# A change to a kernel

A Trainium2 kernel in raw Bass. Each change is traced through the code before it is run; then its result is given, and at the end why.

## The inputs

The reference program's inputs, by name, type and shape:

~~~text
x: float32 [16, 224, 512]
ctx_1024: float32 [16, 750, 512]
L0_xattn_Wq: float32 [512, 512]
L0_xattn_bq: float32 [512]
L0_xattn_Wk: float32 [512, 512]
L0_xattn_bk: float32 [512]
L0_xattn_Wv: float32 [512, 512]
L0_xattn_bv: float32 [512]
L0_xattn_Wo: float32 [512, 512]
L0_xattn_bo: float32 [512]
L0_ffn_w_gate: float32 [1408, 512]
L0_ffn_w_up: float32 [1408, 512]
L0_ffn_w_down: float32 [512, 1408]
~~~

## The kernel

This version passes the check below. Parts that the changes do not touch are left out, as marked.

~~~python
import concourse.bass as bass
from concourse import mybir
from contextlib import ExitStack
F32 = mybir.dt.float32
F32R = mybir.dt.float32r
U32 = mybir.dt.uint32
ALU = mybir.AluOpType
ACT = mybir.ActivationFunctionType
AX = mybir.AxisListType
P = 128
D = 512
KC = D // P
DK = 32
HG = P // DK
NG = D // P
SQ = 224
QH = SQ // 2
SK = 750
KT = 6
KW = SK // KT
SKP = (KT - 1) * KW + P + 1
KSPLIT = (0, 376, SK)
SHIFT = 3 * DK
MT = HG * SQ // P
STK = SHIFT + MT
F = 1408
FC = F // P
CH = (0, 512, 1024, F)
BLK = 16
RAWS = 4
EARLY_TILES = 16
LATE_RAWS = 5
OPERANDS = 6 * KC * D + 2 * KC * SKP + 2 * KC * SQ
EARLY = 2 * 2 * KC * P
LATE = 2 * FC - EARLY_TILES
GATE_UP = [(n, i) for lo in (0, 4, 8) for n in (0, 1) for i in range(lo, min(lo + 4, FC))]
EPS = 1e-5
PASSES = ((0, 0), (0, 1), (1, 0))
EXP_MASK = 0x7F800000
TIE_DOWN = 1.0 - 2.0 ** -22
ROUND = 1.5 * 2.0 ** 22
QSTEPS = 9
def reached(engine, sem, count):
    if not isinstance(count, int) or count > 0:
        engine.wait_ge(sem, count)
FFN_SLOTS = (0, 1, 3)
PROJECTIONS = ("k", "q", "v", "xt", "out", "first_turn")
PLACES = (
# ... lines 49 to 149 left out
def attend_units(g):
    at = PLACES[g % NG]
    return [(place, (kind, g, p)) for kind, places in (("pv", "pv"),) for p, place in enumerate(at[places])]
def slot_units(g, first, last):
    at = PLACES[g]
    placed = [(float(i), ("score", g, i // 4, i % 4)) for i in range(12)]
    def add(where, *units):
        places = where if isinstance(where, tuple) else (where,)
        placed.extend(zip(places, units))
# ... lines 159 to 214 left out
        g, at = (2, 1.5 + 1.25 * j) if j < 8 else (3, 0.3 + 1.3 * (j - 8))
# ... lines 216 to 224 left out
        g, at = (2, 6.2 + 1.2 * s) if s < 5 else (3, 0.4 + 1.2 * (s - 5))
# ... lines 226 to 228 left out
def batch_units(first, last):
    return [u for g in range(NG) for u in slot_units(g, first, last)]
SPLIT_ORDER = (1, 0, 2, 3)
def start_units():
    units = [("load_x", 0), ("load_biases", 0), ("load_w", 1), ("load_w", 0)]
# ... lines 234 to 248 left out
LAST_UNITS = last_units()
END_UNITS = [unit for place, unit in sorted(attend_units(NG - 1), key=lambda item: item[0]) if place >= 12]
END_UNITS += [("ffn_store", 2), ("inverse", 3, 0), ("inverse", 3, 1), ("heads", 3), ("heads_hi", 3), ("sum_lo", 3), ("out", 0, 0), ("out", 0, 1)]
END_UNITS += [("store_x1", 0, 0), ("store_x1", 0, 1), ("ffn_regroup", 2)]
def attention(nc, ctx, dram, ident, ln_consts, x1, ffn_raw, ffn_quant, ffn_squares, batches, region, ctx_raw, early, gate_up, xqt, fs):
    def sb(name, shape, dt=F32):
        return ctx.enter_context(nc.sbuf_tensor(name, shape, dt))
    def bank(name):
        return ctx.enter_context(nc.psum_tensor(name, [P, 512], F32))
    def sem(name):
        return ctx.enter_context(nc.semaphore(name))
    taken = [0, 0]
    def take(whole, rows, cols):
        n = 0 if whole is region else 1
        at = taken[n]
        taken[n] += rows * cols
        flat = whole[:, at:at + rows * cols]
        return flat if rows == 1 else flat.rearrange("p (r c) -> p r c", r=rows)
    w_hi_lo = [[take(region, KC, D) for h in range(2)] for n in range(3)]
    w_hi_lo.append([sb(f"wo_{h}", [P, KC, D], F32R) for h in ("hi", "lo")])
    W_K, W_Q, W_V, W_O = range(4)
# ... lines 270 to 294 left out
    res = sb("res", [QH, 2, D])
# ... lines 296 to 336 left out
    x1_done = sem("x1_done")
# ... lines 338 to 340 left out
    x1_stored = fs["x1_stored"]
# ... lines 342 to 364 left out
    STACK_DMAS = 5 * HG
    def index_of(unit, b):
        kind = unit[0]
        if kind == "v":
            return ((b + unit[1]) * 2 + unit[2]) * KT + unit[3]
        per = {"score": 12, "max": 2 * MT, "shift": 1, "k": 2, "q": 1, "pv": 3, "sum": 1}
        if kind in per:
            place = unit[2] * 4 + unit[3] if kind == "score" else unit[2] if len(unit) > 2 else 0
            return (b * NG + unit[1]) * per[kind] + place
        return (b + unit[1]) * {"xt": 2, "out": 2, "ctx": KC}[kind] + unit[2]
    def count(b, *unit):
        return index_of(unit, b) + 1
    def stack_count(b, t):
        return (b * (NG // 2) + t // 2 + 1) * 16 * STACK_DMAS
    def low_count(b, t):
        return (b * NG + t + 1) * 16 * HG
    def freed(engine, unit, b):
        kind = unit[0]
        if kind == "first_turn":
            engine.wait_ge(fs["x_lo"], unit[1] + 1)
            return
        done = {"k": lo_done["k"], "q": lo_done["q"], "xt": lo_done["xt"], "v": v_copied, "out": x1_done,
                "max": max_reduced, "shift": shift_copied}[kind]
        reached(engine, done, count(b, *unit))
    def phases(engine, body):
        body(0, start_units(), [None, None], [None] * 3)
        v_end = [("v", 0, 0, KT - 2), ("v", 0, 0, KT - 1)]
        m_end = [("max", 0, 2 * MT - 2), ("max", 0, 2 * MT - 1), ("shift", 0, 0)]
        body(0, batch_units(True, False), [("k", 1, 1), ("v", 0, 0, KT - 1)], list(m_end))
        for b in range(1, batches - 1):
            body(b, batch_units(False, False), list(v_end), list(m_end))
        body(batches - 1, batch_units(False, True), list(v_end), list(m_end))
        w_last = [u for u in batch_units(False, True) if u[0] in PROJECTIONS][-2:]
        body(batches - 1, END_UNITS, w_last, [None] * 3)
# ... lines 399 to 796 left out
        def body(b, units, proj_last, max_last):
            for u in units:
                kind, t = u[0], u[1]
                if kind == "norm":
                    n = 2 * (b + t) + u[2]
                    pool.wait_ge(var_done, n + 1)
                    nc.gpsimd.tensor_tensor(rstd[:, u[2]:u[2] + 1], mean_var[:, u[2], 1:2], ln_consts[0:QH, 1:2],
                                            ALU.add).then_inc(pow_steps, 1)
                    pool.wait_ge(pow_steps, 2 * n + 1)
                    nc.gpsimd.tensor_tensor(rstd[:, u[2]:u[2] + 1], rstd[:, u[2]:u[2] + 1], ln_consts[0:QH, 0:1],
                                            ALU.pow).then_inc(pow_steps, 1)
                elif kind == "first_norm":
                    pool.wait_ge(fs["ln_steps"], 2 * t + 2)
                    nc.gpsimd.tensor_tensor(first_rstd[:, t:t + 1], first_mean_var[:, t, 1:2], ln_consts[:, 1:2],
                                            ALU.add).then_inc(fs["pow_steps"], 1)
                    pool.wait_ge(fs["pow_steps"], 2 * t + 1)
                    nc.gpsimd.tensor_tensor(first_rstd[:, t:t + 1], first_rstd[:, t:t + 1], ln_consts[:, 0:1],
                                            ALU.pow).then_inc(fs["pow_steps"], 1)
                elif kind == "add_bias":
                    reached(pool, res_loaded, 16 * (b + t + 1))
                    if b + t == 0:
                        pool.wait_ge(bo_loaded, 16)
                    for h in range(2):
                        nc.gpsimd.tensor_tensor(res[:, h, :], res[:, h, :], bo_rows[:, :], ALU.add)\
                            .then_inc(bias_added, 1)
# ... lines 822 to 824 left out
        for part in ctx_part:
# ... lines 826 to 832 left out
    def _(sp):
        def share_of(weights, m, b):
            return weights[m][:, b * share:(b + 1) * share]
        heads_of = [slice(j * DK, (j + 1) * DK) for j in range(HG)]
        def rows(tensor, b, h=None):
            view = tensor.rearrange("b (h p) d -> b p h d", h=2)
            if h is None:
                return view[bass.ds(b, 1), :, :, :].rearrange("b p h d -> (b p) h d")
            return view[bass.ds(b, 1), :, h, :].rearrange("b p d -> (b p) d")
        def body(b, units, proj_last, max_last):
            for u in units:
# ... lines 844 to 879 left out
                elif kind == "first_load":
                    sp.wait_ge(made["xt"], 2 * batches)
                    sp.wait_ge(x1_stored, 64)
                    sp.dma_start(xn_whole[:, t, :], x1.rearrange("b s d -> (b s) d").rearrange("(n p) d -> n p d", p=P)[
                        bass.ds(t, 1), :, :].rearrange("a p d -> (a p) d")).then_inc(fs["x_loaded"][t], 16)
                elif kind == "turn_load":
                    if t < 2:
                        sp.wait_ge(regrouped[t], 16 * HG * FC)
                    n, i = GATE_UP[t]
                    reached(sp, turn_lo, t - RAWS + 1)
# ... lines 890 to 901 left out
                elif kind == "store_x1":
                    reached(sp, x1_done, count(b, "out", t, u[2]))
                    sp.dma_start(rows(x1, b + t, u[2]), res[:, u[2], :]).then_inc(x1_stored, 16)
                elif kind == "stack_low":
                    par = t % 2
# ... lines 907 to 925 left out
        phases(sp, body)
def by_quarter(ap):
    return ap.rearrange("p (g c j) -> p c g j", g=HG, c=KC)
def in_quarters(ap):
    return ap.rearrange("p c (g j) -> p c g j", g=HG)
def quantize_step(nc, n, x, a, out, work, scales):
    width = x.shape[1]
    nb = width // BLK
    amax, scale, inv = (s[:, 0:nb] for s in scales)
    power, t = (w[:, 0:width] for w in work)
    def blocks(ap):
        return ap.rearrange("p (n k) -> p n k", k=BLK)
    def spread(ap):
        return ap.unsqueeze(2).to_broadcast([P, nb, BLK])
    dve = nc.vector
    if n == 1:
        return dve.tensor_reduce(amax, blocks(x), AX.X, ALU.max, apply_absolute_value=True)
    if n == 2:
        return dve.tensor_scalar(scale, amax, 1.0 / 6.0, 1e-12, ALU.mult, ALU.max)
    if n == 3:
        return dve.reciprocal(inv, scale)
    if n == 4:
        return dve.scalar_tensor_tensor(blocks(a), blocks(x), TIE_DOWN, spread(inv), ALU.mult, ALU.mult)
    if n == 5:
        return dve.tensor_scalar(power.bitcast(U32), a.bitcast(U32), EXP_MASK, None, ALU.bitwise_and)
    if n == 6:
        return dve.tensor_scalar(power, power, 1.0, None, ALU.max)
    if n == 7:
        return dve.scalar_tensor_tensor(t, power, ROUND, a, ALU.mult, ALU.add)
    if n == 8:
        return dve.scalar_tensor_tensor(t, power, -ROUND, t, ALU.mult, ALU.add)
    return dve.tensor_tensor(blocks(out), blocks(t), spread(scale), ALU.mult)
def period_units(n, first=None, left=None):
    def has(k):
        return (first is None or first + k >= 0) and (left is None or k < left)
    def quant(*steps):
        return [("quant", n, s, has(-1), has(2)) for s in steps if has(-1) or has(2)]
    def when(k, *units):
        return list(units) if has(k) else []
    return [*when(3, ("load", n + 3)), *when(0, ("gate_up", n, 0)), *quant(1, 2),
            *when(-3, ("store", n - 3)), *quant(3, 4), *when(-1, ("load_res", n - 1)),
            *when(1, ("turn_x", n + 1)), *when(-2, ("turn_h", n - 2, 0, has(1))),
            *when(3, ("norm", n + 3)), *when(0, ("hidden", n, 0), ("gate_up", n, 1)),
            *quant(5), *when(1, ("turn_x_lo", n + 1)), *quant(6), *when(-2, ("turn_h_lo", n - 2, 0)),
            *when(-2, ("turn_h", n - 2, 1, has(1)), ("down", n - 2, 0), ("turn_h", n - 2, 2, has(1))),
            *quant(7), *when(0, ("hidden", n, 1)), *when(-2, ("turn_h_lo", n - 2, 1)),
            *when(3, ("normalize", n + 3)), *when(0, ("gate_up", n, 2)), *quant(8),
            *when(-2, ("turn_h_lo", n - 2, 2)),  *when(0, ("hidden", n, 2)),
            *when(-2, ("down", n - 2, 1), ("down", n - 2, 2)), *quant(9)]
def ffn_start_units():
    units = [("load", 2)] + [("late_load", k) for k in range(LATE_RAWS)]
    for k in range(LATE):
        units += [("late_turn", k), ("late_turn_lo", k)] + [("late_load", k + LATE_RAWS)]
    return units + [("norm", 2), ("normalize", 2)]
def with_late(units, turns):
    out = []
    left = list(turns)
    for u in units:
        out.append(u)
        if u[0] == "gate_up":
            now, left = left[:2], left[2:]
            for i in now:
                out += [("late_turn", i)] + ([("late_load", i + LATE_RAWS)] if i + LATE_RAWS < LATE + FC else [])
        if u[0] == "hidden":
            now = [i for i in turns if ("late_turn", i) in out and ("late_turn_lo", i) not in out]
            out += [("late_turn_lo", i) for i in now]
    return out + [("late_turn_lo", i) for i in turns if ("late_turn_lo", i) not in out]
def feed_forward(nc, ctx, x1, out, ffn, ident, ln_consts, tiles, ffn_quant, xqt, fs):
    def sb(name, shape, dt=F32):
        return ctx.enter_context(nc.sbuf_tensor(name, shape, dt))
    def bank(name):
        return ctx.enter_context(nc.psum_tensor(name, [P, 512], F32))
    def sem(name):
        return ctx.enter_context(nc.semaphore(name))
    W = F + D
    xn = [sb(f"f_xn{i}", [P, D]) for i in range(2)]
    hidden = sb("f_hidden", [P, W])
    scaled = sb("f_scaled", [P, W])
    work = [sb(f"f_{n}", [P, W]) for n in ("power", "round")]
    scales = [sb(f"f_{n}", [P, W // BLK]) for n in ("amax", "scale", "inv_scale")]
    quantized = sb("f_quantized", [P, W])
    hqt = [sb(f"f_hqt{h}", [P, FC, P], F32R) for h in range(2)]
    late_raw = [hqt[r // 3][:, (r % 3) * KC:(r % 3 + 1) * KC, :].bitcast(F32).rearrange("p m k -> p (m k)")
                if r % 3 < 2 else sb(f"f_late_raw{r}", [P, D])[:, :] for r in range(LATE_RAWS)]
    act_gate = [sb(f"f_act_gate{i}", [P, 512]) for i in range(2)]
    res = [sb(f"f_res{i}", [P, D]) for i in range(2)]
    stats = sb("f_stats", [P, 6])
# ... lines 1013 to 1017 left out
    turn_bank = [bank(f"turn_bank{i}") for i in range(2)]
# ... lines 1019 to 1025 left out
    q_steps = fs["q_steps"]
    x_turned = fs["x_turned"]
    x_hi = fs["x_hi"]
    x_lo = fs["x_lo"]
    late_loaded = [sem(f"f_late_loaded{r}") for r in range(LATE_RAWS)]
    late_hi = sem("f_late_hi")
    late_lo = sem("f_late_lo")
    gated = sem("f_gate_up_made")
    silu_done = sem("f_silu_done")
    hidden_done = sem("f_hidden_done")
    h_turned = sem("f_h_turned")
    h_hi = sem("f_h_hi")
    h_lo = sem("f_h_lo")
    down_part = sem("f_down_part")
    y_done = sem("f_y_done")
    def phases(engine, body):
        body(0, ffn_start_units())
        body(0, with_late([u for u in period_units(0, first=0) if u[0] not in ("turn_x", "turn_x_lo")], range(LATE, LATE + 6)))
        body(0, with_late(period_units(1, first=1), range(LATE + 6, LATE + FC)))
        body(0, period_units(2, first=2))
        with engine.Fori(1, tiles // 2 - 2) as i:
            body(i, period_units(1) + period_units(2))
        for n in range(1, 6):
            body(tiles // 2 - 2, period_units(n, left=4 - n))
        body(tiles // 2 - 2, [("store", 3)])
    def late_tile(k):
        if k < LATE:
            n, i = GATE_UP[EARLY_TILES + k]
            return n, i, [ffn[n][h][:, :, i * P:(i + 1) * P] for h in range(2)]
        return 2, k - LATE, [ffn[2][h][:, k - LATE, :].rearrange("p (m k) -> p m k", m=KC) for h in range(2)]
    def quant_count(tile, step):
        return QSTEPS * tile + step
    def chunk(c):
        return slice(CH[c], CH[c + 1])
    def by_chunk(ap):
        return ap.rearrange("p (m k) -> p m k", k=P)
    block = ctx.enter_context(nc.Block())
    @block.sync
    def _(sp):
        batches = x1.shape[0]
        xs = x1.rearrange("b s d -> (b s) d").rearrange("(n p) d -> n p d", p=P)
        ys = out.rearrange("b s d -> (b s) d").rearrange("(n p) d -> n p d", p=P)
        def body(i, units):
            for kind, n, *_rest in units:
                tile = 2 * i + n
                if kind == "load":
                    reached(sp, x_normed, tile - 1)
                    sp.dma_start(xn[n % 2][:, :], xs[bass.ds(tile, 1), :, :].rearrange("a p d -> (a p) d"))\
                        .then_inc(x_loaded[n % 2], 16)
                elif kind == "late_load":
                    m, at, _ = late_tile(n)
                    if n == LATE:
                        sp.wait_ge(fs["x1_stored"], 32 * batches)
                        sp.wait_ge(fs["regrouped"][2], 16 * HG * FC)
                    reached(sp, late_lo, n - LATE_RAWS + 1)
                    sp.dma_start(late_raw[n % LATE_RAWS], ffn_quant[m][:, at * D:(at + 1) * D])\
                        .then_inc(late_loaded[n % LATE_RAWS], 16)
                elif kind == "load_res":
                    reached(sp, stored[n % 2], 16 * (i + n // 2))
                    sp.dma_start(res[n % 2][:, :], xs[bass.ds(tile, 1), :, :].rearrange("a p d -> (a p) d"))\
                        .then_inc(res_loaded[n % 2], 16)
                elif kind == "store":
                    reached(sp, y_done, tile + 1)
                    sp.dma_start(ys[bass.ds(tile, 1), :, :].rearrange("a p d -> (a p) d"), res[n % 2][:, :])\
                        .then_inc(stored[n % 2], 16)
        phases(sp, body)
        for par in range(2):
            sp.wait_ge(stored[par], 16 * (tiles // 2))
    @block.tensor
    def _(pe):
        def body(i, units):
            for kind, n, *rest in units:
                tile = 2 * i + n
                if kind == "turn_x":
                    reached(pe, q_steps, quant_count(tile, QSTEPS))
                    reached(pe, x_lo, tile)
                    reached(pe, h_lo, 3 * (tile - 4) + 2)
                    for c in range(KC):
                        col = F + c * P
                        last = nc.tensor.transpose(turn_bank[0][:, c * P:(c + 1) * P], quantized[:, col:col + P],
                                                   ident[:, :])
                    last.then_inc(x_turned, 1)
                elif kind == "gate_up":
                    c = rest[0]
                    q = 3 * tile + c
                    par = (3 * n + c) % 2
                    w = CH[c + 1] - CH[c]
                    reached(pe, x_lo, tile + 1)
                    if isinstance(tile, int) and tile == 0 and c == 2:
                        pe.wait_ge(late_lo, LATE)
                    reached(pe, hidden_done, q - 1)
                    for m, banks in ((0, gate_bank), (1, up_bank)):
                        k = 0
                        for kc in range(KC):
                            for xs_, ws in PASSES:
                                last = nc.tensor.matmul(banks[par][:, 0:w], xqt[n % 2][xs_][:, kc, :],
                                                        ffn[m][ws][:, kc, chunk(c)], start=(k == 0), stop=(k == 11))
                                k += 1
                    last.then_inc(gated, 1)
                elif kind == "turn_h":
                    c, after_x = rest
                    q = 3 * tile + c
                    reached(pe, q_steps, quant_count(tile + 3, QSTEPS))
                    reached(pe, h_lo, q - 1 if c else q)
                    if c == 1 and after_x:
                        reached(pe, x_lo, tile + 4)
                    for m in range(CH[c] // P, CH[c + 1] // P):
                        col = m * P - CH[c]
                        last = nc.tensor.transpose(turn_bank[1 - c % 2][:, col:col + P],
                                                   quantized[:, m * P:(m + 1) * P], ident[:, :])
                    last.then_inc(h_turned, 1)
                elif kind == "down":
                    c = rest[0]
                    q = 3 * tile + c
                    reached(pe, h_lo, q + 1)
                    if c == 0:
                        reached(pe, y_done, tile)
                        pe.wait_ge(late_lo, LATE + FC)
                    for m in range(CH[c] // P, CH[c + 1] // P):
                        for k, (hs, ws) in enumerate(PASSES):
                            last = nc.tensor.matmul(down_bank[n % 2][:, :], hqt[hs][:, m, :], ffn[2][ws][:, m, :],
                                                    start=(m == 0 and k == 0), stop=(m == FC - 1 and k == 2))
                    last.then_inc(down_part, 1)
        phases(pe, body)
    @block.scalar
    def _(act):
        def body(i, units):
            for kind, n, *rest in units:
                tile = 2 * i + n
                if kind == "turn_x":
                    act.wait_ge(x_turned, tile + 1)
                    nc.scalar.activation(xqt[n % 2][0][:, :, :], by_chunk(turn_bank[0][:, :]),
                                         ACT.Copy).then_inc(x_hi, 1)
                elif kind == "late_turn":
                    act.wait_ge(late_loaded[n % LATE_RAWS], 16 * (n // LATE_RAWS) + 16)
                    nc.scalar.activation(in_quarters(late_tile(n)[2][0]), by_quarter(late_raw[n % LATE_RAWS]),
                                         ACT.Copy).then_inc(late_hi, 1)
                elif kind == "gate_up":
                    c = rest[0]
                    q = 3 * tile + c
                    par = (3 * n + c) % 2
                    w = CH[c + 1] - CH[c]
                    act.wait_ge(gated, q + 1)
                    reached(act, hidden_done, q - 1)
                    nc.scalar.activation(act_gate[par][:, 0:w], gate_bank[par][:, 0:w],
                                         ACT.Silu).then_inc(silu_done, 1)
                elif kind == "turn_h":
                    c = rest[0]
                    q = 3 * tile + c
                    w = CH[c + 1] - CH[c]
                    if isinstance(tile, int) and tile == 0 and c == 0:
                        act.wait_ge(late_lo, LATE + FC)
                    act.wait_ge(h_turned, q + 1)
                    reached(act, down_part, q - 2)
                    nc.scalar.activation(hqt[0][:, CH[c] // P:CH[c + 1] // P, :],
                                         by_chunk(turn_bank[1 - c % 2][:, 0:w]), ACT.Copy).then_inc(h_hi, 1)
        phases(act, body)
    @block.gpsimd
    def _(pool):
        def body(i, units):
            for kind, n, *_rest in units:
                tile = 2 * i + n
                if kind == "norm":
                    pool.wait_ge(ln_steps, 2 * tile + 2)
                    nc.gpsimd.tensor_tensor(rstd[:, :], mean_var[:, 1:2], ln_consts[:, 1:2],
                                            ALU.add).then_inc(pow_steps, 1)
                    pool.wait_ge(pow_steps, 2 * tile + 1)
                    nc.gpsimd.tensor_tensor(rstd[:, :], rstd[:, :], ln_consts[:, 0:1],
                                            ALU.pow).then_inc(pow_steps, 1)
        phases(pool, body)
    @block.vector
    def _(dve):
        def body(i, units):
            for kind, n, *rest in units:
                tile = 2 * i + n
                if kind == "norm":
                    dve.wait_ge(x_loaded[n % 2], 16 * (i + n // 2) + 16)
                    nc.vector.bn_stats(stats[:, :], xn[n % 2][:, :]).then_inc(ln_steps, 1)
                    dve.wait_ge(ln_steps, 2 * tile + 1)
                    nc.vector.memset(spacer[:, :], 0.0)
                    nc.vector.bn_aggr(mean_var[:, :], stats[:, :]).then_inc(ln_steps, 1)
                elif kind == "normalize":
                    dve.wait_ge(pow_steps, 2 * tile + 2)
                    nc.vector.tensor_scalar(hidden[:, F:W], xn[n % 2][:, :], mean_var[:, 0:1], rstd[:, :],
                                            ALU.subtract, ALU.mult).then_inc(x_normed, 1)
                elif kind == "quant":
                    step, with_h, with_x = rest
                    if step > 1:
                        dve.wait_ge(q_steps, quant_count(tile + 2, step - 1))
                    else:
                        if with_x:
                            reached(dve, x_normed, tile + 3)
                        if with_h:
                            reached(dve, hidden_done, 3 * tile)
                    if step == QSTEPS and with_x:
                        reached(dve, x_turned, tile + 2)
                    if step == QSTEPS and with_h:
                        reached(dve, h_turned, 3 * (tile - 1))
                    cols = slice(0 if with_h else F, W if with_x else F)
                    blks = slice(cols.start // BLK, cols.stop // BLK)
                    quantize_step(nc, step, hidden[:, cols], scaled[:, cols], quantized[:, cols],
                                  [w[:, cols] for w in work], [s[:, blks] for s in scales]).then_inc(q_steps, 1)
                elif kind == "late_turn_lo":
                    dve.wait_ge(late_hi, n + 1)
                    hi, lo = late_tile(n)[2]
                    nc.vector.tensor_tensor(in_quarters(lo), by_quarter(late_raw[n % LATE_RAWS]),
                                            in_quarters(hi).bitcast(F32), ALU.subtract).then_inc(late_lo, 1)
                elif kind == "turn_x_lo":
                    dve.wait_ge(x_hi, tile + 1)
                    nc.vector.tensor_tensor(xqt[n % 2][1][:, :, :], by_chunk(turn_bank[0][:, :]),
                                            xqt[n % 2][0][:, :, :].bitcast(F32), ALU.subtract).then_inc(x_lo, 1)
                elif kind == "hidden":
                    c = rest[0]
                    par = (3 * n + c) % 2
                    w = CH[c + 1] - CH[c]
                    dve.wait_ge(silu_done, 3 * tile + c + 1)
                    if c == 0:
                        dve.wait_ge(q_steps, quant_count(tile + 2, 4))
                    nc.vector.tensor_tensor(hidden[:, chunk(c)], act_gate[par][:, 0:w], up_bank[par][:, 0:w],
                                            ALU.mult).then_inc(hidden_done, 1)
                elif kind == "turn_h_lo":
                    c = rest[0]
                    w = CH[c + 1] - CH[c]
                    part = slice(CH[c] // P, CH[c + 1] // P)
                    dve.wait_ge(h_hi, 3 * tile + c + 1)
                    nc.vector.tensor_tensor(hqt[1][:, part, :], by_chunk(turn_bank[1 - c % 2][:, 0:w]),
                                            hqt[0][:, part, :].bitcast(F32), ALU.subtract).then_inc(h_lo, 1)
                elif kind == "store":
                    dve.wait_ge(down_part, 3 * tile + 3)
                    dve.wait_ge(res_loaded[n % 2], 16 * (i + n // 2) + 16)
                    nc.vector.tensor_tensor(res[n % 2][:, :], down_bank[n % 2][:, :], res[n % 2][:, :],
                                            ALU.add).then_inc(y_done, 1)
        phases(dve, body)
def cross_attention_ffn(nc, dram, out):
    batches = dram["x"].shape[0]
    x1 = nc.dram_tensor("x1_scratch", (batches, SQ, D), F32, kind="Internal").ap()
    ffn_raw = [dram[n] for n in ("gate", "up", "down")]
    ffn_squares = [nc.dram_tensor(f"ffn_squares{n}", w.shape, F32, kind="Internal").ap() for n, w in enumerate(ffn_raw)]
    ffn_quant = [nc.dram_tensor(f"ffn_quant{n}", w.shape, F32, kind="Internal").ap() for n, w in enumerate(ffn_raw)]
    with ExitStack() as whole:
        def keep(name, shape, dt=F32):
            return whole.enter_context(nc.sbuf_tensor(name, shape, dt))
        ident = keep("ident", [P, P])
        ln_consts = keep("ln_consts", [P, 2])
        with ExitStack() as ctx:
            region = ctx.enter_context(nc.sbuf_tensor("attention_operands", [P, OPERANDS], F32R))
            ctx_raw = ctx.enter_context(nc.sbuf_tensor("ctx_raw", [P, KC, SK], F32))
        gate_up_whole = keep("gate_up", [P, OPERANDS + KC * SK], F32R)
        early = keep("early", [P, EARLY + 2 * P], F32R)
        gate_up = [[gate_up_whole[:, (2 * n + h) * KC * F:(2 * n + h + 1) * KC * F].rearrange("p (c f) -> p c f", c=KC)
                    for h in range(2)] for n in range(2)]
        xqt = [[early[:, (2 * i + h) * KC * P:(2 * i + h + 1) * KC * P].rearrange("p (c k) -> p c k", c=KC)
                for h in range(2)] for i in range(2)]
        def sem(name):
            return whole.enter_context(nc.semaphore(name))
        fs = {n: sem(f"f_{n}") for n in ("ln_steps", "pow_steps", "x_normed", "q_steps", "x_turned", "x_hi", "x_lo",
                                         "x1_stored")}
# ... lines 1283 to 1287 left out
                      xqt, fs)
        down = [keep(f"ffn_down_{h}", [P, FC, D], F32R) for h in ("hi", "lo")]
        with ExitStack() as ctx:
            feed_forward(nc, ctx, x1, out, [*gate_up, down], ident, ln_consts, batches * SQ // P, ffn_quant, xqt, fs)
def kernel(x, ctx_1024, L0_xattn_Wq, L0_xattn_bq, L0_xattn_Wk, L0_xattn_bk, L0_xattn_Wv, L0_xattn_bv,
           L0_xattn_Wo, L0_xattn_bo, L0_ffn_w_gate, L0_ffn_w_up, L0_ffn_w_down):
    import numpy as np
    import concourse.bacc as bacc
    from concourse.bass_utils import run_bass_kernel_spmd
    nc = bacc.Bacc("TRN2", target_bir_lowering=False, num_devices=1, dynamic_dma_scratch_size=2048)
    batches = x.shape[0]
    def turned(w):
        return np.ascontiguousarray(np.asarray(w).T.reshape(KC, P, D).transpose(1, 0, 2))
    def gate_columns(w):
        return np.ascontiguousarray(np.asarray(w).reshape(FC, P, KC, HG, DK).transpose(1, 0, 3, 2, 4).reshape(P, -1))
    def down_columns(w):
        return np.ascontiguousarray(np.asarray(w).reshape(KC, P, FC, HG, DK).transpose(1, 2, 3, 0, 4).reshape(P, -1))
    def columns(b):
        return np.ascontiguousarray(np.asarray(b).reshape(KC, P).T)
    arrays = {
        "x": np.ascontiguousarray(x),
        "ctx": np.ascontiguousarray(np.asarray(ctx_1024).reshape(batches, SK, KC, P).transpose(0, 3, 2, 1)),
        "wq": turned(L0_xattn_Wq), "wk": turned(L0_xattn_Wk), "wv": turned(L0_xattn_Wv), "wo": turned(L0_xattn_Wo),
        "bq": columns(L0_xattn_bq), "bk": columns(L0_xattn_bk), "bv": columns(L0_xattn_bv),
        "bo": np.ascontiguousarray(L0_xattn_bo),
        "gate": gate_columns(L0_ffn_w_gate), "up": gate_columns(L0_ffn_w_up), "down": down_columns(L0_ffn_w_down),
    }
    dram = {n: nc.dram_tensor(f"in_{n}", a.shape, mybir.dt.from_np(a.dtype), kind="ExternalInput").ap()
            for n, a in arrays.items()}
    out = nc.dram_tensor("out_0", x.shape, F32, kind="ExternalOutput").ap()
    cross_attention_ffn(nc, dram, out)
    result = run_bass_kernel_spmd(nc, [{f"in_{n}": a for n, a in arrays.items()}], core_ids=[0])
    return result.results[0]["out_0"]
~~~

## The check

Each version is built for the chip and then run in the instruction-level simulator with its race detector on. The run must end, and the outputs must be finite and agree with the reference within bounds. A version can fail by a data race, a semaphore race, a deadlock, NaN or inf, wrong values, a read of memory that it has not written, or a refusal by the build. The simulator fills memory that was never written with NaN and refuses most reads of bytes that still belong to an earlier tile.

## Change 1, to the kernel above

~~~diff
--- before.py
+++ after.py
@@ -29,7 +29,7 @@
 BLK = 16
 RAWS = 4
 EARLY_TILES = 16
-LATE_RAWS = 5
+LATE_RAWS = 4
 OPERANDS = 6 * KC * D + 2 * KC * SKP + 2 * KC * SQ
 EARLY = 2 * 2 * KC * P
 LATE = 2 * FC - EARLY_TILES
@@ -962,18 +962,35 @@
         return [("quant", n, s, has(-1), has(2)) for s in steps if has(-1) or has(2)]
     def when(k, *units):
         return list(units) if has(k) else []
-    return [*when(3, ("load", n + 3)), *when(0, ("gate_up", n, 0)), *quant(1, 2),
-            *when(-3, ("store", n - 3)), *quant(3, 4), *when(-1, ("load_res", n - 1)),
-            *when(1, ("turn_x", n + 1)), *when(-2, ("turn_h", n - 2, 0, has(1))),
-            *when(3, ("norm", n + 3)), *when(0, ("hidden", n, 0), ("gate_up", n, 1)),
-            *quant(5), *when(1, ("turn_x_lo", n + 1)), *quant(6), *when(-2, ("turn_h_lo", n - 2, 0)),
-            *when(-2, ("turn_h", n - 2, 1, has(1)), ("down", n - 2, 0), ("turn_h", n - 2, 2, has(1))),
-            *quant(7), *when(0, ("hidden", n, 1)), *when(-2, ("turn_h_lo", n - 2, 1)),
-            *when(3, ("normalize", n + 3)), *when(0, ("gate_up", n, 2)), *quant(8),
-            *when(-2, ("turn_h_lo", n - 2, 2)),  *when(0, ("hidden", n, 2)),
-            *when(-2, ("down", n - 2, 1), ("down", n - 2, 2)), *quant(9)]
+    spread = [("strips", n, has(-1), has(2))] if has(-1) or has(2) else []
+    bounce = [("bounce", n, has(-1), has(2))] if has(-1) or has(2) else []
+    hidden_at = {0: 0, 1: 6, 2: 6}.get(first, 8)
+    def quant_and_hidden(*steps):
+        return [u for s in steps for u in quant(s) + (when(0, ("hidden", n, 0)) if s == hidden_at else [])]
+    return [*when(0, ("gate_up", n, 0)), *(when(0, ("hidden", n, 0)) if hidden_at == 0 else []),
+            *quant_and_hidden(1, 2, 3, 4, 5, 6), *when(3, ("norm", n + 3)),
+            *quant_and_hidden(7), *when(-3, ("store", n - 3)), *when(-1, ("load_res", n - 1)), *when(4, ("load", n + 4)),
+            *when(-2, ("h_hi", n - 2)), *when(1, ("x_hi", n + 1)), *quant_and_hidden(8),
+            *when(3, ("normalize", n + 3)), *quant(9),
+            *when(-2, ("h_lo", n - 2)), *when(0, ("gate_up", n, 1), ("hidden", n, 1), ("gate_up", n, 2)),
+            *([("strips", n, has(-1), has(2))] if has(-1) or has(2) else []), *when(1, ("x_lo", n + 1)),
+            *when(-2, *[("down", n - 2, c) for c in range(3)]), *when(0, ("hidden", n, 2)),
+            *([("bounce", n, has(-1), has(2))] if has(-1) or has(2) else [])]
+def ffn_last_units():
+    def last(c, *steps):
+        return [("last_quant", 3, c, s) for s in steps]
+    def quant(*steps):
+        return [("quant", 3, s, True, False) for s in steps]
+    return [("gate_up", 3, 0), *quant(1, 2, 3, 4, 5, 6, 7, 8), ("h_hi", 1), ("hidden", 3, 0), *quant(9), ("h_lo", 1),
+            ("gate_up", 3, 1), ("store", 0), ("load_res", 2), *last(0, 1, 2, 3, 4), ("hidden", 3, 1), *last(0, 5, 6),
+            ("gate_up", 3, 2), ("turn_h", 2, 0), ("turn_h", 2, 1), ("turn_h_lo", 2, 0), ("turn_h_lo", 2, 1),
+            ("down", 1, 0), ("turn_h", 2, 2), ("hidden", 3, 2), *last(0, 7, 8, 9), ("turn_h_lo", 2, 2),
+            ("down", 1, 1), ("down", 1, 2), ("turn_h", 3, 0), *last(1, 1, 2, 3, 4, 5, 6, 7, 8, 9),
+            ("store", 1), ("load_res", 3), ("down", 2, 0), ("turn_h_lo", 3, 0), ("turn_h", 3, 1), ("down", 2, 1),
+            *last(2, 1, 2, 3, 4, 5, 6, 7, 8, 9), ("turn_h_lo", 3, 1), ("down", 2, 2), ("turn_h", 3, 2), ("down", 3, 0),
+            ("turn_h_lo", 3, 2), ("store", 2), ("down", 3, 1), ("down", 3, 2), ("store", 3)]
 def ffn_start_units():
-    units = [("load", 2)] + [("late_load", k) for k in range(LATE_RAWS)]
+    units = [("load", 2), ("load", 3)] + [("late_load", k) for k in range(LATE_RAWS)]
     for k in range(LATE):
         units += [("late_turn", k), ("late_turn_lo", k)] + [("late_load", k + LATE_RAWS)]
     return units + [("norm", 2), ("normalize", 2)]
@@ -990,7 +1007,7 @@
             now = [i for i in turns if ("late_turn", i) in out and ("late_turn_lo", i) not in out]
             out += [("late_turn_lo", i) for i in now]
     return out + [("late_turn_lo", i) for i in turns if ("late_turn_lo", i) not in out]
-def feed_forward(nc, ctx, x1, out, ffn, ident, ln_consts, tiles, ffn_quant, xqt, fs):
+def feed_forward(nc, ctx, x1, out, ffn, ident, ln_consts, tiles, ffn_quant, strips_dram, xqt, fs):
     def sb(name, shape, dt=F32):
         return ctx.enter_context(nc.sbuf_tensor(name, shape, dt))
     def bank(name):
@@ -998,15 +1015,19 @@
     def sem(name):
         return ctx.enter_context(nc.semaphore(name))
     W = F + D
+    WC = W // P
     xn = [sb(f"f_xn{i}", [P, D]) for i in range(2)]
     hidden = sb("f_hidden", [P, W])
     scaled = sb("f_scaled", [P, W])
     work = [sb(f"f_{n}", [P, W]) for n in ("power", "round")]
     scales = [sb(f"f_{n}", [P, W // BLK]) for n in ("amax", "scale", "inv_scale")]
     quantized = sb("f_quantized", [P, W])
+    in_squares = quantized[:, :].rearrange("p (k c j) -> p c k j", c=HG, j=DK)
+    strips = sb("f_strips", [P, HG, WC, DK])
+    turned = sb("f_turned", [P, HG, WC, DK])
     hqt = [sb(f"f_hqt{h}", [P, FC, P], F32R) for h in range(2)]
-    late_raw = [hqt[r // 3][:, (r % 3) * KC:(r % 3 + 1) * KC, :].bitcast(F32).rearrange("p m k -> p (m k)")
-                if r % 3 < 2 else sb(f"f_late_raw{r}", [P, D])[:, :] for r in range(LATE_RAWS)]
+    late_raw = [hqt[r // 2][:, (r % 2) * KC:(r % 2 + 1) * KC, :].bitcast(F32).rearrange("p m k -> p (m k)")
+                for r in range(LATE_RAWS)]
     act_gate = [sb(f"f_act_gate{i}", [P, 512]) for i in range(2)]
     res = [sb(f"f_res{i}", [P, D]) for i in range(2)]
     stats = sb("f_stats", [P, 6])
@@ -1034,20 +1055,24 @@
     silu_done = sem("f_silu_done")
     hidden_done = sem("f_hidden_done")
     h_turned = sem("f_h_turned")
+    last_steps = [sem(f"f_last_quant_steps{c}") for c in range(3)]
+    strips_made = sem("f_strips_made")
+    strips_stored = sem("f_strips_stored")
+    turned_loaded = sem("f_turned_loaded")
     h_hi = sem("f_h_hi")
     h_lo = sem("f_h_lo")
     down_part = sem("f_down_part")
     y_done = sem("f_y_done")
     def phases(engine, body):
         body(0, ffn_start_units())
-        body(0, with_late([u for u in period_units(0, first=0) if u[0] not in ("turn_x", "turn_x_lo")], range(LATE, LATE + 6)))
-        body(0, with_late(period_units(1, first=1), range(LATE + 6, LATE + FC)))
-        body(0, period_units(2, first=2))
-        with engine.Fori(1, tiles // 2 - 2) as i:
-            body(i, period_units(1) + period_units(2))
-        for n in range(1, 6):
-            body(tiles // 2 - 2, period_units(n, left=4 - n))
-        body(tiles // 2 - 2, [("store", 3)])
+        late = [range(LATE, LATE + 5), range(LATE + 5, LATE + FC)]
+        for tile in range(tiles - 1):
+            i, n = (0, tile) if tile < 3 else ((tile - 1) // 2, 1 + (tile - 1) % 2)
+            units = period_units(n, first=tile, left=tiles - tile)
+            if tile == 0:
+                units = [u for u in units if u[0] not in ("x_hi", "x_lo")]
+            body(i, with_late(units, late[tile]) if tile < 2 else units)
+        body(tiles // 2 - 2, ffn_last_units())
     def late_tile(k):
         if k < LATE:
             n, i = GATE_UP[EARLY_TILES + k]
@@ -1057,6 +1082,14 @@
         return QSTEPS * tile + step
     def chunk(c):
         return slice(CH[c], CH[c + 1])
+    def chunks_of(with_h, with_x):
+        return slice(0 if with_h else FC, WC if with_x else FC)
+    def turned_chunks(lo, hi):
+        return turned[:, :, lo:hi, :].rearrange("p g k j -> p k g j")
+    def in_strips(ap):
+        return ap.rearrange("p k (g j) -> p k g j", j=DK)
+    def last_columns(c):
+        return slice(F, W) if c == 0 else chunk(c)
     def by_chunk(ap):
         return ap.rearrange("p (m k) -> p m k", k=P)
     block = ctx.enter_context(nc.Block())
@@ -1074,8 +1107,9 @@
                         .then_inc(x_loaded[n % 2], 16)
                 elif kind == "late_load":
                     m, at, _ = late_tile(n)
+                    if n == 0:
+                        sp.wait_ge(fs["x1_stored"], 32 * batches)
                     if n == LATE:
-                        sp.wait_ge(fs["x1_stored"], 32 * batches)
                         sp.wait_ge(fs["regrouped"][2], 16 * HG * FC)
                     reached(sp, late_lo, n - LATE_RAWS + 1)
                     sp.dma_start(late_raw[n % LATE_RAWS], ffn_quant[m][:, at * D:(at + 1) * D])\
@@ -1084,6 +1118,20 @@
                     reached(sp, stored[n % 2], 16 * (i + n // 2))
                     sp.dma_start(res[n % 2][:, :], xs[bass.ds(tile, 1), :, :].rearrange("a p d -> (a p) d"))\
                         .then_inc(res_loaded[n % 2], 16)
+                elif kind == "bounce":
+                    part = chunks_of(*_rest)
+                    there = strips_dram[n % 2]
+                    sp.wait_ge(strips_made, tile + 1)
+                    reached(sp, turned_loaded, 16 * HG * (tile - 1))
+                    sp.dma_start(there.rearrange("p (c k j) -> p c k j", c=HG, j=DK)[:, :, part, :],
+                                 strips[:, :, part, :]).then_inc(strips_stored, 16)
+                    sp.wait_ge(strips_stored, 16 * (tile + 1))
+                    sp.wait_ge(x_lo, tile + 2)
+                    reached(sp, h_lo, 3 * (tile - 1))
+                    for c in range(HG):
+                        sp.dma_start(turned[c * DK:(c + 1) * DK, :, part, :], there.rearrange(
+                            "(g i) (c k j) -> c i g k j", i=DK, c=HG, j=DK)[bass.ds(c, 1), :, :, part, :].rearrange(
+                                "a i g k j -> (a i) g k j")).then_inc(turned_loaded, 16)
                 elif kind == "store":
                     reached(sp, y_done, tile + 1)
                     sp.dma_start(ys[bass.ds(tile, 1), :, :].rearrange("a p d -> (a p) d"), res[n % 2][:, :])\
@@ -1096,16 +1144,7 @@
         def body(i, units):
             for kind, n, *rest in units:
                 tile = 2 * i + n
-                if kind == "turn_x":
-                    reached(pe, q_steps, quant_count(tile, QSTEPS))
-                    reached(pe, x_lo, tile)
-                    reached(pe, h_lo, 3 * (tile - 4) + 2)
-                    for c in range(KC):
-                        col = F + c * P
-                        last = nc.tensor.transpose(turn_bank[0][:, c * P:(c + 1) * P], quantized[:, col:col + P],
-                                                   ident[:, :])
-                    last.then_inc(x_turned, 1)
-                elif kind == "gate_up":
+                if kind == "gate_up":
                     c = rest[0]
                     q = 3 * tile + c
                     par = (3 * n + c) % 2
@@ -1123,23 +1162,27 @@
                                 k += 1
                     last.then_inc(gated, 1)
                 elif kind == "turn_h":
-                    c, after_x = rest
+                    c = rest[0]
                     q = 3 * tile + c
-                    reached(pe, q_steps, quant_count(tile + 3, QSTEPS))
-                    reached(pe, h_lo, q - 1 if c else q)
-                    if c == 1 and after_x:
-                        reached(pe, x_lo, tile + 4)
+                    cols = chunk(c)
+                    if tile == tiles - 1:
+                        cols = last_columns(c)
+                        pe.wait_ge(last_steps[c], QSTEPS)
+                    else:
+                        pe.wait_ge(q_steps, quant_count(tile + 3, QSTEPS))
+                    pe.wait_ge(h_lo, q - 1 if c else q)
                     for m in range(CH[c] // P, CH[c + 1] // P):
                         col = m * P - CH[c]
+                        at = cols.start + col
                         last = nc.tensor.transpose(turn_bank[1 - c % 2][:, col:col + P],
-                                                   quantized[:, m * P:(m + 1) * P], ident[:, :])
+                                                   quantized[:, at:at + P], ident[:, :])
                     last.then_inc(h_turned, 1)
                 elif kind == "down":
                     c = rest[0]
                     q = 3 * tile + c
                     reached(pe, h_lo, q + 1)
                     if c == 0:
-                        reached(pe, y_done, tile)
+                        reached(pe, y_done, tile - 1)
                         pe.wait_ge(late_lo, LATE + FC)
                     for m in range(CH[c] // P, CH[c + 1] // P):
                         for k, (hs, ws) in enumerate(PASSES):
@@ -1152,10 +1195,16 @@
         def body(i, units):
             for kind, n, *rest in units:
                 tile = 2 * i + n
-                if kind == "turn_x":
-                    act.wait_ge(x_turned, tile + 1)
-                    nc.scalar.activation(xqt[n % 2][0][:, :, :], by_chunk(turn_bank[0][:, :]),
+                if kind == "x_hi":
+                    act.wait_ge(turned_loaded, 16 * HG * (tile - 1))
+                    reached(act, gated, 3 * (tile - 1))
+                    nc.scalar.activation(in_strips(xqt[n % 2][0]), turned_chunks(FC, WC),
                                          ACT.Copy).then_inc(x_hi, 1)
+                elif kind == "h_hi":
+                    act.wait_ge(turned_loaded, 16 * HG * (tile + 2))
+                    act.wait_ge(late_lo, LATE + FC)
+                    reached(act, down_part, 3 * tile)
+                    nc.scalar.activation(in_strips(hqt[0][:, :, :]), turned_chunks(0, FC), ACT.Copy).then_inc(h_hi, 3)
                 elif kind == "late_turn":
                     act.wait_ge(late_loaded[n % LATE_RAWS], 16 * (n // LATE_RAWS) + 16)
                     nc.scalar.activation(in_quarters(late_tile(n)[2][0]), by_quarter(late_raw[n % LATE_RAWS]),
@@ -1173,9 +1222,7 @@
                     c = rest[0]
                     q = 3 * tile + c
                     w = CH[c + 1] - CH[c]
-                    if isinstance(tile, int) and tile == 0 and c == 0:
-                        act.wait_ge(late_lo, LATE + FC)
-                    act.wait_ge(h_turned, q + 1)
+                    act.wait_ge(h_turned, q + 1 - 3 * (tiles - 2))
                     reached(act, down_part, q - 2)
                     nc.scalar.activation(hqt[0][:, CH[c] // P:CH[c + 1] // P, :],
                                          by_chunk(turn_bank[1 - c % 2][:, 0:w]), ACT.Copy).then_inc(h_hi, 1)
@@ -1217,29 +1264,49 @@
                             reached(dve, x_normed, tile + 3)
                         if with_h:
                             reached(dve, hidden_done, 3 * tile)
-                    if step == QSTEPS and with_x:
-                        reached(dve, x_turned, tile + 2)
-                    if step == QSTEPS and with_h:
-                        reached(dve, h_turned, 3 * (tile - 1))
+                    if step == QSTEPS:
+                        reached(dve, strips_made, tile)
                     cols = slice(0 if with_h else F, W if with_x else F)
                     blks = slice(cols.start // BLK, cols.stop // BLK)
                     quantize_step(nc, step, hidden[:, cols], scaled[:, cols], quantized[:, cols],
                                   [w[:, cols] for w in work], [s[:, blks] for s in scales]).then_inc(q_steps, 1)
+                elif kind == "last_quant":
+                    c, step = rest
+                    if step > 1:
+                        dve.wait_ge(last_steps[c], step - 1)
+                    else:
+                        dve.wait_ge(hidden_done, 3 * tile + c + 1)
+                        dve.wait_ge(q_steps, quant_count(tile + 2, QSTEPS))
+                    if step == QSTEPS and c > 0:
+                        dve.wait_ge(h_turned, 3)
+                    cols = last_columns(c)
+                    blks = slice(cols.start // BLK, cols.stop // BLK)
+                    quantize_step(nc, step, hidden[:, chunk(c)], scaled[:, cols], quantized[:, cols],
+                                  [w[:, cols] for w in work], [s[:, blks] for s in scales]).then_inc(last_steps[c], 1)
                 elif kind == "late_turn_lo":
                     dve.wait_ge(late_hi, n + 1)
                     hi, lo = late_tile(n)[2]
                     nc.vector.tensor_tensor(in_quarters(lo), by_quarter(late_raw[n % LATE_RAWS]),
                                             in_quarters(hi).bitcast(F32), ALU.subtract).then_inc(late_lo, 1)
-                elif kind == "turn_x_lo":
+                elif kind == "strips":
+                    part = chunks_of(*rest)
+                    dve.wait_ge(q_steps, quant_count(tile + 2, QSTEPS))
+                    reached(dve, strips_stored, 16 * tile)
+                    nc.vector.transpose(strips[:, :, part, :], in_squares[:, :, part, :]).then_inc(strips_made, 1)
+                elif kind == "x_lo":
                     dve.wait_ge(x_hi, tile + 1)
-                    nc.vector.tensor_tensor(xqt[n % 2][1][:, :, :], by_chunk(turn_bank[0][:, :]),
-                                            xqt[n % 2][0][:, :, :].bitcast(F32), ALU.subtract).then_inc(x_lo, 1)
+                    nc.vector.tensor_tensor(in_strips(xqt[n % 2][1]), turned_chunks(FC, WC),
+                                            in_strips(xqt[n % 2][0]).bitcast(F32), ALU.subtract).then_inc(x_lo, 1)
+                elif kind == "h_lo":
+                    dve.wait_ge(h_hi, 3 * tile + 3)
+                    nc.vector.tensor_tensor(in_strips(hqt[1][:, :, :]), turned_chunks(0, FC),
+                                            in_strips(hqt[0][:, :, :]).bitcast(F32), ALU.subtract).then_inc(h_lo, 3)
                 elif kind == "hidden":
                     c = rest[0]
                     par = (3 * n + c) % 2
                     w = CH[c + 1] - CH[c]
                     dve.wait_ge(silu_done, 3 * tile + c + 1)
-                    if c == 0:
+                    if c == 0 and tile > 0:
                         dve.wait_ge(q_steps, quant_count(tile + 2, 4))
                     nc.vector.tensor_tensor(hidden[:, chunk(c)], act_gate[par][:, 0:w], up_bank[par][:, 0:w],
                                             ALU.mult).then_inc(hidden_done, 1)
@@ -1260,6 +1327,7 @@
     batches = dram["x"].shape[0]
     x1 = nc.dram_tensor("x1_scratch", (batches, SQ, D), F32, kind="Internal").ap()
     ffn_raw = [dram[n] for n in ("gate", "up", "down")]
+    strips_dram = [nc.dram_tensor(f"strips{i}_scratch", (P, F + D), F32, kind="Internal").ap() for i in range(2)]
     ffn_squares = [nc.dram_tensor(f"ffn_squares{n}", w.shape, F32, kind="Internal").ap() for n, w in enumerate(ffn_raw)]
     ffn_quant = [nc.dram_tensor(f"ffn_quant{n}", w.shape, F32, kind="Internal").ap() for n, w in enumerate(ffn_raw)]
     with ExitStack() as whole:
@@ -1288,7 +1356,7 @@
                       xqt, fs)
         down = [keep(f"ffn_down_{h}", [P, FC, D], F32R) for h in ("hi", "lo")]
         with ExitStack() as ctx:
-            feed_forward(nc, ctx, x1, out, [*gate_up, down], ident, ln_consts, batches * SQ // P, ffn_quant, xqt, fs)
+            feed_forward(nc, ctx, x1, out, [*gate_up, down], ident, ln_consts, batches * SQ // P, ffn_quant, strips_dram, xqt, fs)
 def kernel(x, ctx_1024, L0_xattn_Wq, L0_xattn_bq, L0_xattn_Wk, L0_xattn_bk, L0_xattn_Wv, L0_xattn_bv,
            L0_xattn_Wo, L0_xattn_bo, L0_ffn_w_gate, L0_ffn_w_up, L0_ffn_w_down):
     import numpy as np
~~~

### Trace

1. The hunks in order.
   - `LATE_RAWS` goes from 5 to 4.
   - `period_units` is rewritten with `strips`, `bounce`, `x_hi`, `x_lo`, `h_hi`, `h_lo`. `ffn_last_units` is new, and the start gains `("load", 3)`.
   - New SBUF tensors are `strips` and `turned`. `late_raw` lies wholly in `hqt`.
   - New semaphores are `last_steps[3]`, `strips_made`, `strips_stored` and `turned_loaded`.
   - `phases` is unrolled. The `x1_stored` wait moves to late load 0.
   - SP gets `bounce` through `strips_dram`. PE loses `turn_x` and keeps `turn_h` for the last two tiles.
   - `down` waits `y_done >= tile - 1`. ACT, DVE and the DRAM scratch follow suit.

2. Space. In bytes per partition: `ident` and `ln_consts` 520, `gate_up_whole` (20112+3000)*4 = 92448, `early` 9216, `down` 45056; sum 147240. Feed-forward: `xn` 4096, `hidden`+`scaled` 15360, `work` 15360, scales 1440, `quantized` 7680, `strips`+`turned` 15360, `hqt` 11264, `act_gate` 4096, `res` 4096, `stats` 24; sum 78776. Together 226016. The Trainium skill's SBUF page gives 224 KiB = 229376 active with a scratch reserve, here set to 2048, which leaves about 227,200. About 1,200 bytes remain for the small tensors (`mean_var`, `rstd`, `spacer`), whose allocation lines are left out. It fits, narrowly.

3. Layout of the transpose. `in_squares` maps column k*128+c*32+j. After 32x32 transposes, `strips[g*32+i, c, k, j]` = Q[g*32+j, k*128+c*32+i]. The bounce gives `turned[c*32+i, g, k, j]` the same value, so the partition is the feature within chunk k and g*32+j is the token. `turned_chunks` and `in_strips` both view it as p k g j. WC = 15, x chunks 11..14, h chunks 0..10. The VectorE page allows only 32x32 blocks, which is what this asks for. In the DMAs k and j are contiguous on each side, so partition, g (or c) and a run remain.

4. Do first trips leave chunks unwritten? Period 0 has `with_h` false, so `strips`, `bounce` and quant cover only x. Period 1's `x_hi` reads only 11..14. Its `h_hi` is absent, since first-2 < 0. Period 2's `h_hi` for tile 0 waits `turned_loaded >= 128`, after bounce 1, which carries h of tile 0. All read bytes are written.

5. Bounce T, buffer reuse. The store to `strips_dram[T%2]` waits `turned_loaded` 64(T-1), so the loads of bounce T-2 have landed. The load waits `strips_stored` 16(T+1), the full completion that the DMA page asks for between dependent DMAs. `turned` is overwritten after `x_lo >= T+2` (period T's `x_lo` of tile T+1) and `h_lo >= 3(T-1)` (period T's `h_lo` of tile T-2). T=0: `x_lo` 2 comes from the earlier phase. T=5: 7 and 12. Last T=tiles-2: tiles and 3(tiles-3). DVE issues both without needing bounce T, so there is no cycle. Could another bounce's increments meet `turned_loaded >= 64T`? Bounce T's loads wait for `x_lo`, which follows `x_hi`, which waited 64T; none is early.

6. `strips` on DVE waits quant 9 and `strips_stored` 16T. Quant 9 waits `strips_made >= tile`, protecting `quantized`. `x_hi` waits `gated >= 3(tile-1)`: tile 5 reuses tile 3's `xqt`, whose last gate_up gives 12 = 3*4. `h_hi` waits `down_part >= 3*tile`, all downs of earlier tiles. The low halves follow their high halves, so those orders carry over.

7. Late weights. `late_raw` r=0..3 takes chunks 0..7 of each 11-chunk `hqt`. Start turns 0..5 and loads 0..9; period 0 turns 6..10 and loads 10..14; period 1 turns 11..16 and loads 15, 16. Load 14 waits `late_lo >= 11`, supplied after hidden 2 of period 0, before anything needing bounce 0. `h_hi` waits `late_lo` 17, so the raws are dead when `hqt` is written.

8. `hidden(T,0)` against quant's reads: it waits step 4 and sits after step 6 or 8. For tile 0 it sits before step 1, but quant 0 reads only F:W. `normalize(T+3)` rewrites x after step 8, and steps 5 onward waited on step 4. PE `gate_up(T,2)` needs only hidden 0. DVE hidden 1 needs silu 1, which ACT issues after `h_hi` and `x_hi`; both need only earlier periods. No cycle.

9. Is ("load", 3) too early now? It reads rows 384..511, batches 1 and 2, and precedes the `x1_stored` wait. `tiles` must be a whole even number, so `batches` is a multiple of 8 and the possibly unfinished stores are the latest ones. `res` is a single buffer reloaded each batch; the line ordering its reload after the store is left out. The underlying attention bytes for `xn[1]` and the shifted `hqt` depend on omitted allocations. The new wait before late load 0 drains all `res` stores before `hqt` is filled.

10. `load(T+4)` waits `x_normed >= T+3`, so tile T+2 is out of that parity's `xn`. `load_res(T-1)` follows store T-3 and its `stored` count. `down(T-2,0)` waits `y_done >= T-3`, covering tile T-4, the last user of that down bank. The relaxed wait is exact.

11. Final units, t=tiles.
   - PE `turn_h(2,2)` stands before `down(1,1)`, while ACT's `turn_h(2,1)` waits `down_part` 3(t-2)-1. Is that a cycle? `turn_h(2,2)` needs `h_lo` 3(t-2)+1, from `turn_h_lo(2,0)`, which needs only `down(1,0)`, already issued. It opens.
   - `turn_h(3,0)` waits `h_lo` 3(t-1), given by `turn_h_lo(2,2)`; ACT then needs `down(2,0)`, next on PE. `turn_h(3,2)` needs `turn_h_lo(3,0)`. `down(3,0)` needs `y_done` t-2, store 1. All are reachable.
   - ACT's `h_turned` counts run 1..6 after subtracting 3(t-2).

12. Last quant. c=0 writes F:W, free once quant 9 passed `strips_made`; c=1,2 write h chunks after `h_turned >= 3`. PE reads through `last_columns(c)` after nine steps. Widths 512, 512, 384 match. The q_steps target quant_count(t+1, 9) equals the final quant's count.

13. Weighing. Counts, layouts and the tail order close. The riskiest new access is the four-part DMA into `turned` from reused DRAM, closed by `sp.wait_ge(strips_stored, 16 * (tile + 1))` and `sp.wait_ge(x_lo, tile + 2)`. What remains is the narrow space margin and overlays hidden by omitted lines. The forecast is a pass.

Verdict before the run: it passes the check (chance of passing: 77 in 100).

### Result

The version passed the check. It also gave the right result on a Trainium2 chip.

## Why change 1 passed

A near version failed with a data race:

~~~text
RaceCondition: Single-core race (core 0)
WRITE(f_hqt0) without proper synchronization with prior op READ(res) that updates f_x1_stored to 496, but this WRITE only waited on f_x1_stored >= 480. Both are SDMA packets (numbered per (queue, engine) ring, over the whole run, in the order their producers registered them): prior is packets on HWDGE queue of SP (qSPDynamicHW) engines 0,1,2,3,4,5,6,7,8,9,10,11,12,13,14,15 (#1862 on engine 0); current is packets on HWDGE queue of SP (qSPDynamicHW) engines 0,1,2,3,4,5,6,7,8,9,10,11,12,13,14,15 (#1871 on engine 0): the two DMAs spray these bytes over their engines differently (or the simulator d [cut]
[cut]
~~~

From that version to this one:

~~~diff
--- before.py
+++ after.py
@@ -1066,5 +1066,5 @@
     def phases(engine, body):
         body(0, ffn_start_units())
-        late = [range(0, LATE), range(LATE, LATE + 4), range(LATE + 4, LATE + 8), range(LATE + 8, LATE + FC)]
+        late = [range(LATE, LATE + 5), range(LATE + 5, LATE + FC)]
         for tile in range(tiles - 1):
             i, n = (0, tile) if tile < 3 else ((tile - 1) // 2, 1 + (tile - 1) % 2)
@@ -1072,5 +1072,5 @@
             if tile == 0:
                 units = [u for u in units if u[0] not in ("x_hi", "x_lo")]
-            body(i, with_late(units, late[tile + 1]) if tile < 3 else units)
+            body(i, with_late(units, late[tile]) if tile < 2 else units)
         body(tiles // 2 - 2, ffn_last_units())
     def late_tile(k):
@@ -1108,6 +1108,7 @@
                 elif kind == "late_load":
                     m, at, _ = late_tile(n)
+                    if n == 0:
+                        sp.wait_ge(fs["x1_stored"], 32 * batches)
                     if n == LATE:
-                        sp.wait_ge(fs["x1_stored"], 32 * batches)
                         sp.wait_ge(fs["regrouped"][2], 16 * HG * FC)
                     reached(sp, late_lo, n - LATE_RAWS + 1)
~~~

The fragile place is the first feed-forward write into `f_hqt0`. `late_raw` slots 0 and 1 lie in `hqt[0]`, and the near version's message shows that those bytes were also read from attention's `res` by `store_x1` DMAs.

Each batch makes two stores of 16, so `f_x1_stored` ends at 32 * batches. The message's prior store raises it to 496, while the `f_hqt0` write had waited only for 480. The source of that 480 wait is in lines left out.

In the near version `sp.wait_ge(fs["x1_stored"], 32 * batches)` stood under `if n == LATE`, at load 6. Loads 0 and 1 already fill `hqt[0]` before that. The message names no load, so load 0 or 1 is likely. The passing version puts the wait under `if n == 0`, so every `res` store has landed before the first late load.

Both DMAs sit on SP's queue. The deciding rule: the two DMAs spray these bytes over their engines differently, as the message says, so the same queue does not order them; waiting for the full completion semaphore, as the Trainium skill's DMA page asks, does.

The kernel before the change also had the wait at `LATE`. There `strips` and `turned` (15360 bytes) did not precede `hqt`, so it likely lay on other bytes.

The trace in hindsight. The forecast was right. Step 9 decided it: it saw that `res` may still be feeding unfinished stores, that `hqt` has shifted, and that the wait before late load 0 drains them. Step 13 named the DMA into `turned` as riskiest and left the `hqt` overlay as a doubt, although step 9 had closed it. Steps 2 and 9 rested on left-out lines: the small tensors after `stats`, the attention allocations and the guard on the `res` reload. The build settles the narrow space margin of about 1,200 bytes before those tensors. The passing check settles the doubt about the early load into `xn[1]`.

To carry over. When new buffers shift a later phase's tensors onto memory an earlier phase still stores from, check that the first DMA write into them waits for the full completion count of those stores, even on the same queue.
